# A change to a kernel

A Trainium2 kernel in Tile for eight cores. Each change is traced through the code before it is run; then its result is given, and at the end why.

## The inputs

From the reference program:

~~~python
kernel_name = 'mk_conv_seq_d2_conv_nchw512_r4_beae93'
~~~

The reference program's inputs, by name, type and shape, before any split over the cores:

~~~text
x: bfloat16 [16, 128, 32, 32]
L0_conv_norm_w: bfloat16 [128]
L0_conv_norm_b: bfloat16 [128]
L0_conv_qkv_w: bfloat16 [384, 128]
L0_conv_qkv_b: bfloat16 [384]
L0_conv_proj_w: bfloat16 [128, 128]
L0_conv_proj_b: bfloat16 [128]
L1_conv_norm1_w: bfloat16 [1, 128, 1, 1]
L1_conv_conv_w: bfloat16 [128, 128]
L1_conv_conv_b: bfloat16 [128]
L1_conv_norm2_w: bfloat16 [1, 128, 1, 1]
L1_conv_ffn_w1: bfloat16 [512, 128]
L1_conv_ffn_b1: bfloat16 [512]
L1_conv_ffn_w2: bfloat16 [128, 512]
L1_conv_ffn_b2: bfloat16 [128]
~~~

## The kernel

This version passes the check below.

~~~python
import concourse.bass as bass
import concourse.tile as tile
from concourse import mybir
from concourse.libnrt import (
    PhysicalAddress,
    get_dma_mask_from_physical,
    logical_to_physical_core_id,
)
F32 = mybir.dt.float32
BF16 = mybir.dt.bfloat16
I32 = mybir.dt.int32
ACTF = mybir.ActivationFunctionType
ALU = mybir.AluOpType
ET = mybir.EngineType
C = 128
L = 1024
NIMG = 2
BLOCKS = [(0, 0, 512), (0, 512, 512), (1, 0, 256), (1, 512, 512), (1, 256, 256)]
NB = len(BLOCKS)
NMID = 3
MCOLS = [sum(w for _, _, w in BLOCKS[:b]) for b in range(NMID + 1)]
PIECES = [[(c, 256) for c in range(0, w, 256)] for _, _, w in BLOCKS]
LAG = 2
UG = 3
TAIL = (
    "3A 0E 4V 4N 4O 3B 0e 4n 2E 3b 4L 0F 0S 3C 4l 0G 0T 1E 4R 2F 1e 3D 4r 1F 4A 3E 2S 1S 4B 4b 1G 3e 1T 4C 3F 3S 4D 3G 4E 4F 3T 4S"
)
WARM = (8, 1, 3)
MID_WARM = (6, 4)
WARM_COLS = {False: 768, True: 256}
SAFE = 82944.0
def input_shard_spec():
    return {"x": (("core_a", "core_b", "hbm"), None, None, None)}
def kernel(tc, ins, outs):
    nc = tc.nc
    ins = {k: v[tuple(slice(None) for _ in v.shape)] for k, v in ins.items()}
    out = outs[0][:, :, :, :]
    out_v = out.rearrange("(r i) c h w -> i c r (h w)", i=NIMG)
    x_v = ins["x"].rearrange("i c h w -> i c (h w)")
    from contextlib import ExitStack
    with ExitStack() as es:
        cst = es.enter_context(tc.tile_pool(name="cst", bufs=1))
        stg = es.enter_context(tc.tile_pool(name="stg", bufs=1))
        ppool = es.enter_context(tc.tile_pool(name="pp", bufs=6))
        wk = es.enter_context(tc.tile_pool(name="wk", bufs=2))
        wl = es.enter_context(tc.tile_pool(name="wl", bufs=1))
        fb = es.enter_context(tc.tile_pool(name="fb", bufs=2))
        ps_m = es.enter_context(
            tc.tile_pool(name="ps_m", bufs=2, space=bass.MemoryType.PSUM)
        )
        s_scope = es.enter_context(ExitStack())
        ps_s = s_scope.enter_context(
            tc.tile_pool(name="ps_s", bufs=2, space=bass.MemoryType.PSUM)
        )
        tail = {}
        def misc(shape=(C, 512), dt=F32):
            if tail:
                tail["n"] += 1
                if tail["n"] % 3 == 0:
                    return tail["t"].tile(list(shape), dt, name="misc", tag="t")
            return ps_m.tile(list(shape), dt, name="misc", tag="m")
        def stile():
            return ps_s.tile([C, UG * 512], F32, name="sps", tag="s")
        parts = [(b, k) for b in range(NB) for k in range(len(PIECES[b]))]
        sem_of = {p: a for a, p in enumerate(parts)}
        recv = {(b, k): stg.tile([C, 8, PIECES[b][k][1]], BF16, name=f"recv{b}{k}") for b, k in parts}
        ysb = {(b, k): stg.tile([C, PIECES[b][k][1]], BF16, name=f"ysb{b}{k}") for b, k in parts}
        cc = es.enter_context(
            tc.collective(
                replica_groups=[list(range(8))],
                shared_outs=[r[:] for r in recv.values()],
                sems=len(parts),
            )
        )
        ms = tc.manual_schedule(engines={ET.PE, ET.Activation, ET.DVE, ET.Pool})
        es.enter_context(ms)
        xs = [cst.tile([C, L], BF16, name=f"x{i}") for i in range(NIMG)]
        nc.sync.dma_start(out=xs[0][:, 0:512], in_=x_v[0, :, 0:512])
        nc.scalar.dma_start(out=xs[0][:, 512:1024], in_=x_v[0, :, 512:1024])
        qw_nat = cst.tile([C, 3, C], BF16, name="qw_nat")
        nc.sync.dma_start(
            out=qw_nat[:], in_=ins["L0_conv_qkv_w"].rearrange("(t p) c -> p t c", p=C)
        )
        NV = 11
        vecs = cst.tile([NV, C], BF16, name="vecs")
        vec_srcs = [
            ins["L0_conv_norm_w"],
            ins["L0_conv_norm_b"],
            ins["L0_conv_proj_b"],
            ins["L1_conv_conv_b"],
            ins["L1_conv_ffn_b2"],
            ins["L1_conv_norm1_w"].rearrange("a c h w -> (a c h w)"),
            ins["L1_conv_norm2_w"].rearrange("a c h w -> (a c h w)"),
        ]
        qb_row = cst.tile([1, 3 * C], BF16, name="qb_row")
        nc.scalar.dma_start(out=vecs[0:1, :], in_=vec_srcs[0][None, :])
        nc.sync.dma_start(out=vecs[1:2, :], in_=vec_srcs[1][None, :])
        nc.scalar.dma_start(out=qb_row[:], in_=ins["L0_conv_qkv_b"][None, :])
        nc.scalar.preload_act_table_set("exp_and_others")
        nc.sync.dma_start(out=xs[1][:], in_=x_v[1])
        for i in range(2, 7):
            nc.sync.dma_start(out=vecs[i : i + 1, :], in_=vec_srcs[i][None, :])
        nc.sync.dma_start(
            out=vecs[7:11, :], in_=ins["L1_conv_ffn_b1"].rearrange("(t c) -> t c", c=C)
        )
        pw_nat = cst.tile([C, C], BF16, name="pw_nat")
        nc.sync.dma_start(out=pw_nat[:], in_=ins["L0_conv_proj_w"])
        cw_nat = cst.tile([C, C], BF16, name="cw_nat")
        nc.sync.dma_start(out=cw_nat[:], in_=ins["L1_conv_conv_w"])
        w1_nat = cst.tile([C, 4, C], BF16, name="w1_nat")
        nc.sync.dma_start(
            out=w1_nat[:], in_=ins["L1_conv_ffn_w1"].rearrange("(t p) c -> p t c", p=C)
        )
        w2_nat = cst.tile([C, 4 * C], BF16, name="w2_nat")
        nc.sync.dma_start(out=w2_nat[:], in_=ins["L1_conv_ffn_w2"])
        ident = cst.tile([C, C], BF16, name="ident")
        identf = cst.tile([C, C], F32, name="identf")
        nc.gpsimd.memset(identf[:], 0.0)
        nc.gpsimd.affine_select(
            out=identf[:], in_=identf[:], compare_op=ALU.not_equal, fill=1.0, base=0,
            pattern=[[-1, C]], channel_multiplier=1,
        )
        neg_half = cst.tile([C, 8], F32, name="neg_half")
        nc.gpsimd.memset(neg_half[:], -0.5)
        vT = [[cst.tile([C, 4, 8, 32], BF16, name=f"vT{i}{h}") for h in range(2)] for i in range(NIMG)]
        pw_pad = cst.tile([C, 8, 32], BF16, name="pw_pad")
        mneg = cst.tile([C, 4, 4, 32], BF16, name="mneg")
        for h in range(2):
            nc.gpsimd.memset(vT[0][h][:, :, :, 16:32], 1.0)
        nc.gpsimd.memset(mneg[:], 0.0)
        nc.gpsimd.memset(pw_pad[:], 0.0)
        ones_b = cst.tile([C, C], BF16, name="ones_b")
        nc.vector.memset(ones_b[:], 1.0)
        junk = cst.tile([C, 512], BF16, name="junk")
        nc.vector.memset(junk[:], 0.0)
        mean_col = cst.tile([C, 1], BF16, name="mean_col")
        nc.vector.memset(mean_col[:], 1.0 / C)
        wqT = cst.tile([C, 8, 32], BF16, name="wqT")
        wkT = cst.tile([C, 8, 32], BF16, name="wkT")
        wvT = cst.tile([C, 8, 16], BF16, name="wvT")
        nc.vector.memset(wqT[:], 0.0)
        nc.vector.memset(wkT[:], 0.0)
        brow = cst.tile([1, 3, 8, 32], BF16, name="brow")
        nc.vector.memset(brow[:], 0.0)
        nc.vector.memset(brow[:, 1, :, 16:17], 1.0)
        nc.vector.tensor_copy(ident[:], identf[:])
        gsum = cst.tile([C, 32], F32, name="gsum")
        nc.vector.tensor_reduce(
            out=gsum[:], in_=identf[:].rearrange("p (g k) -> p g k", k=4),
            axis=mybir.AxisListType.X, op=ALU.add,
        )
        gmat = cst.tile([C, 32, 4], F32, name="gmat")
        nc.vector.tensor_scalar(
            out=gmat[:], in0=gsum[:, :, None].to_broadcast([C, 32, 4]),
            scalar1=0.25, scalar2=None, op0=ALU.mult,
        )
        hid = [[cst.tile([C, 512], BF16, name=f"hid{i}{h}") for h in range(2)] for i in range(NIMG)]
        qT = [
            [[cst.tile([C, 512], BF16, name=f"q{i}{g}{h}") for h in range(2)] for g in range(2)]
            for i in range(NIMG)
        ]
        kT = [
            [[cst.tile([C, 512], BF16, name=f"k{i}{g}{h}") for h in range(2)] for g in range(2)]
            for i in range(NIMG)
        ]
        vcol = cst.tile([C, NV], F32, name="vcol")
        bcol = cst.tile([C, 6], F32, name="bcol")
        bvb = cst.tile([C, 2], BF16, name="bvb")
        pbias = cst.tile([C, 1], F32, name="pbias")
        pwT = cst.tile([C, 2, C], BF16, name="pwT")
        cwT = cst.tile([C, C], BF16, name="cwT")
        w1T = cst.tile([C, 4 * C], BF16, name="w1T")
        w2T = cst.tile([C, 4, C], BF16, name="w2T")
        dsel = cst.tile([C, 4], BF16, name="dsel")
        hsel = cst.tile([C, 4], BF16, name="hsel")
        hselh = cst.tile([C, 4], F32, name="hselh")
        NW, NBB, PB, CB, B2, N1W, N2W, B1 = range(8)
        gnt = {}
        def gn_stats(i, h):
            if h == 0:
                gnt[i] = cst.tile([C, 2, 6], F32, name=f"bnst{i}")
            nc.vector.bn_stats(
                out=gnt[i][:, h, :], in_=xs[i][:, 512 * h : 512 * h + 512]
            )
        def gn_mm(i):
            st = gnt[i]
            mv = wk.tile([C, 2], F32, name="mv", tag="mv")
            nc.vector.bn_aggr(out=mv[:], in_=st[:].rearrange("p a b -> p (a b)"))
            nc.vector.scalar_tensor_tensor(
                out=mv[:, 1:2], in0=mv[:, 0:1], scalar=mv[:, 0:1], in1=mv[:, 1:2],
                op0=ALU.mult, op1=ALU.add,
            )
            gnt[i] = mv
        def gn_mm2(i):
            st2 = gnt[i]
            gps = misc((C, 2))
            nc.tensor.matmul(
                gps[:], lhsT=gmat[:].rearrange("p g k -> p (g k)"), rhs=st2[:],
                start=True, stop=True,
            )
            gm = wk.tile([C, 5], F32, name="gm", tag="gm")
            nc.vector.tensor_copy(gm[:, 0:1], gps[:, 0:1])
            nc.vector.tensor_scalar(
                out=gm[:, 2:3], in0=gps[:, 0:1], scalar1=-1.0, scalar2=None, op0=ALU.mult
            )
            nc.vector.tensor_scalar(
                out=gm[:, 1:2], in0=gps[:, 1:2], scalar1=1e-5, scalar2=None, op0=ALU.add
            )
            nc.vector.scalar_tensor_tensor(
                out=gm[:, 3:4], in0=gm[:, 0:1], scalar=gm[:, 2:3], in1=gm[:, 1:2],
                op0=ALU.mult, op1=ALU.add,
            )
            rs = wk.tile([C, 3], F32, name="rs", tag="rs")
            nc.gpsimd.tensor_tensor(
                out=rs[:, 0:1], in0=gm[:, 3:4], in1=neg_half[:, 0:1], op=ALU.pow
            )
            gnt[i] = (gm, rs)
        def gn_mw(i):
            gm, rs = gnt[i]
            nc.vector.tensor_tensor(
                out=gm[:, 4:5], in0=gm[:, 0:1], in1=vcol[:, NW : NW + 1], op=ALU.mult
            )
        def gn_scale(i):
            gm, rs = gnt[i]
            nc.vector.tensor_tensor(
                out=rs[:, 1:2], in0=rs[:, 0:1], in1=vcol[:, NW : NW + 1], op=ALU.mult
            )
            nc.vector.scalar_tensor_tensor(
                out=rs[:, 2:3], in0=rs[:, 0:1], scalar=gm[:, 4:5],
                in1=vcol[:, NBB : NBB + 1], op0=ALU.mult, op1=ALU.subtract,
            )
            for h in range(2):
                nc.vector.tensor_scalar(
                    out=hid[i][h][:],
                    in0=xs[i][:, 512 * h : 512 * h + 512],
                    scalar1=rs[:, 1:2], scalar2=rs[:, 2:3],
                    op0=ALU.mult, op1=ALU.subtract,
                )
                if (i, h) == (0, 0):
                    nc.vector.tensor_copy(bcol[:], sa[:, 128:134])
        def qk_mm(dst_ps, i, s, g, h):
            w = (wqT, wkT)[s]
            nc.tensor.matmul(
                dst_ps,
                lhsT=w[:, 4 * g : 4 * g + 4, :].rearrange("c h k -> c (h k)"),
                rhs=hid[i][h][:], start=True, stop=True,
            )
        def qk_evac(src_ps, i, s, g, h, act=False):
            dst = (qT, kT)[s][i][g][h][:]
            bias = bcol[:, 2 * s + g : 2 * s + g + 1]
            if act:
                nc.scalar.activation(out=dst, in_=src_ps, func=ACTF.Identity, bias=bias)
            else:
                nc.vector.tensor_scalar(
                    out=dst, in0=src_ps, scalar1=bias, scalar2=None, op0=ALU.add,
                )
        def warm_up(sp, cols):
            nc.tensor.matmul(
                sp[:, 0:cols], lhsT=ones_b[:], rhs=junk[:, 0:cols],
                start=True, stop=True,
            )
        wt = stile()
        for r in range(WARM[0]):
            warm_up(wt, 512)
        gn_stats(0, 0)
        gn_stats(0, 1)
        gn_mm(0)
        gn_mm2(0)
        warm_up(wt, 512)
        st = stile()
        tp = st[:, 0:192].bitcast(BF16)
        sa = st[:, 512:1024]
        vps = st[:, 1024:1040].bitcast(BF16)
        nc.tensor.transpose(vps[:, 0:2], vecs[0:2, :], ident[0:2, 0:2])
        for t in range(3):
            nc.tensor.transpose(tp[:, C * t : C * t + C], qw_nat[:, t, :], ident[:])
        tpv = tp.rearrange("c (h k) -> c h k", k=48)
        nc.vector.tensor_copy(vcol[:, 0:2], vps[:, 0:2])
        nc.vector.tensor_copy(wqT[:, :, 0:16], tpv[:, :, 0:16])
        gn_mw(0)
        nc.vector.tensor_copy(wkT[:, :, 0:16], tpv[:, :, 16:32])
        qbv = qb_row[:].rearrange("p (h s k) -> p s h k", s=3, k=16)
        nc.scalar.activation(out=brow[:, :, :, 0:16], in_=qbv, func=ACTF.Copy)
        for s in range(3):
            for g in range(2):
                nc.tensor.matmul(
                    sa[:, 128 + 2 * s + g : 128 + 2 * s + g + 1],
                    lhsT=brow[:, s, 4 * g : 4 * g + 4, :].rearrange("p h k -> p (h k)"),
                    rhs=ones_b[0:1, 0:1],
                    start=True, stop=True,
                )
        for r in range(WARM[1]):
            warm_up(wt, 512)
        gn_scale(0)
        sb = misc()
        sc = misc()
        qk_mm(sb[:], 0, 0, 0, 0)
        qk_mm(sc[:], 0, 1, 0, 0)
        for r in range(WARM[2]):
            warm_up(wt, 512)
        qk_evac(sb[:], 0, 0, 0, 0)
        qk_evac(sc[:], 0, 1, 0, 0, act=True)
        nc.vector.tensor_copy(wvT[:], tpv[:, :, 32:48])
        nc.vector.tensor_reduce(
            out=hselh[:], in_=identf[:].rearrange("p (j k) -> p j k", k=32),
            axis=mybir.AxisListType.X, op=ALU.add,
        )
        nc.vector.tensor_copy(hsel[:], hselh[:])
        nc.vector.tensor_copy(
            dsel[:], identf[:].rearrange("p (j k) -> p j k", k=32)[:, :, 16]
        )
        def f_qk(i, s, g, h):
            ps = misc()
            qk_mm(ps[:], i, s, g, h)
            qk_evac(ps[:], i, s, g, h)
        def f_v(i, half):
            ps = misc()
            for t in range(4):
                nc.tensor.matmul(
                    ps[:, 128 * t : 128 * t + 128],
                    lhsT=hid[i][half][:, 128 * t : 128 * t + 128],
                    rhs=wvT[:].rearrange("c h k -> c (h k)"),
                    start=True, stop=True,
                )
            nc.vector.tensor_copy(
                vT[i][half][:, :, :, 0:16],
                ps[:].rearrange("p (s h k) -> p s h k", s=4, h=8),
            )
        flag = [cst.tile([1, 1], I32, name=f"flag{i}") for i in range(3)]
        sqt = {}
        def f_square(i, s, g, h):
            src = (qT, kT)[s][i][g][h]
            t = wk.tile([C, 512], BF16, name="sq", tag=f"sq{s}{g}{h}", bufs=1)
            nc.vector.tensor_tensor(out=t[:], in0=src[:], in1=src[:], op=ALU.mult)
            sqt[(i, s, g, h)] = t
        kmax = [cst.tile([1, 1], F32, name=f"kmax{i}") for i in range(NIMG)]
        def f_norm(i, halves, keys):
            q = [(i, 0, g, h) for g in range(2) for h in halves]
            k = [(i, 1, g, h) for g in range(2) for h in range(2)] if keys else []
            mc = wk.tile([C, 2], BF16, name="mc", tag="mc")
            for tiles in [q + k] if len(q + k) < 7 else [q, k]:
                ps = misc((C, 16 * len(tiles)))
                for a, tl in enumerate(tiles):
                    for t in range(4):
                        nc.tensor.matmul(
                            ps[:, 16 * a + 4 * t : 16 * a + 4 * t + 4],
                            lhsT=sqt[tl][:, 128 * t : 128 * t + 128],
                            rhs=hsel[:], start=True, stop=True,
                        )
                for c, part in enumerate((q, k)):
                    if part and part[0] in tiles:
                        a = 16 * tiles.index(part[0])
                        nc.vector.tensor_reduce(
                            out=mc[:, c : c + 1], in_=ps[:, a : a + 16 * len(part)],
                            axis=mybir.AxisListType.X, op=ALU.max,
                        )
                if tiles is not k and len(q + k) > 6:
                    yield 1
            yield mc
        def f_flag2(fl, i, mc, keys):
            n = 1 + keys
            ps = misc((1, n, C))
            for s in range(n):
                nc.tensor.matmul(
                    ps[:, s, :], lhsT=mc[:, s : s + 1], rhs=ident[:],
                    start=True, stop=True,
                )
            m2 = wk.tile([1, 2], F32, name="m2", tag="m2")
            nc.vector.tensor_reduce(
                out=m2[:, 0:n], in_=ps[:], axis=mybir.AxisListType.X, op=ALU.max,
            )
            if keys:
                nc.vector.tensor_copy(kmax[i][:], m2[:, 1:2])
            nc.vector.tensor_scalar(
                out=fl[:], in0=m2[:, 0:1], scalar1=kmax[i][:], scalar2=SAFE,
                op0=ALU.mult, op1=ALU.is_le,
            )
        def gen_pro0():
            f_v(0, 0)
            yield 0
            f_qk(0, 1, 0, 1)
            yield 1
            f_qk(0, 0, 1, 0)
            f_square(0, 0, 0, 0)
            f_square(0, 1, 0, 0)
            yield 1
            f_qk(0, 1, 1, 0)
            f_square(0, 1, 0, 1)
            f_square(0, 0, 1, 0)
            yield 1
            f_qk(0, 1, 1, 1)
            f_square(0, 1, 1, 0)
            yield 1
            f_v(0, 1)
            f_square(0, 1, 1, 1)
            yield 1
            (mc,) = f_norm(0, [0], True)
            yield 1
            f_flag2(flag[0], 0, mc, True)
            yield 1
            f_qk(0, 0, 0, 1)
            yield 1
            f_qk(0, 0, 1, 1)
            f_square(0, 0, 0, 1)
            yield 1
            f_square(0, 0, 1, 1)
            yield 2
            (mc,) = f_norm(0, [1], False)
            yield 1
            f_flag2(flag[2], 0, mc, False)
        def gen_w():
            vp = misc((C, 16), BF16)
            nc.tensor.transpose(vp[:, 0:NV], vecs[0:NV, :], ident[0:NV, 0:NV])
            nc.vector.tensor_copy(vcol[:, 2:NV], vp[:, 2:NV])
            nc.vector.tensor_copy(
                pw_pad[:, :, 0:16], pw_nat[:].rearrange("o (h k) -> o h k", k=16)
            )
            yield 1
            pp = misc((C, 2, C), BF16)
            for g in range(2):
                nc.tensor.transpose(
                    pp[:, g, :],
                    pw_pad[:, 4 * g : 4 * g + 4, :].rearrange("o h k -> o (h k)"),
                    ident[:],
                )
            nc.vector.tensor_copy(pwT[:], pp[:])
            nc.vector.tensor_copy(bvb[:], bcol[:, 4:6])
            yield 2
            pb = misc((C, 1))
            for g in range(2):
                nc.tensor.matmul(
                    pb[:], lhsT=pwT[:, g, :], rhs=bvb[:, g : g + 1],
                    start=(g == 0), stop=(g == 1),
                )
            nc.vector.tensor_tensor(
                out=pbias[:], in0=pb[:], in1=vcol[:, PB : PB + 1], op=ALU.add
            )
            yield 1
            cp = misc((C, C), BF16)
            nc.tensor.transpose(cp[:], cw_nat[:], ident[:])
            nc.vector.tensor_copy(cwT[:], cp[:])
            yield 1
            wp = misc((C, 4, C), BF16)
            for t in range(4):
                nc.tensor.transpose(wp[:, t, :], w1_nat[:, t, :], ident[:])
            nc.vector.tensor_scalar(
                out=w1T[:], in0=wp[:].rearrange("c t h -> c (t h)"),
                scalar1=vcol[:, N2W : N2W + 1], scalar2=None, op0=ALU.mult,
            )
            yield 1
            wp2 = misc((C, 4, C), BF16)
            for t in range(4):
                nc.tensor.transpose(wp2[:, t, :], w2_nat[:, C * t : C * t + C], ident[:])
            nc.vector.tensor_copy(w2T[:], wp2[:])
        def gen_img1():
            for h in range(2):
                nc.gpsimd.memset(vT[1][h][:, :, :, 16:32], 1.0)
            gn_stats(1, 0)
            gn_stats(1, 1)
            yield 1
            gn_mm(1)
            yield 1
            gn_mm2(1)
            yield 2
            gn_mw(1)
            gn_scale(1)
            yield 2
            for g in range(2):
                for s in range(2):
                    for h in range(2):
                        f_qk(1, s, g, h)
                        yield 1
                        f_square(1, s, g, h)
                f_v(1, g)
                yield 1
            yield 1
            for mc in f_norm(1, [0, 1], True):
                yield 1
            f_flag2(flag[1], 1, mc, True)
        def put_max(i, parts, sp):
            for g, hf in parts:
                mxs = fb.tile([C, 4, 4, 2], F32, name="mxs", tag="mxs")
                for j in range(4):
                    rows = slice(32 * j, 32 * j + 32)
                    for tt in range(4):
                        for h in range(2):
                            nc.tensor.matmul(
                                sp[:], lhsT=qT[i][g][hf][rows, 128 * tt : 128 * tt + 128],
                                rhs=kT[i][g][h][rows, :], start=True, stop=True,
                            )
                            nc.vector.tensor_reduce(
                                out=mxs[:, tt, j, h : h + 1], in_=sp[:],
                                axis=mybir.AxisListType.X, op=ALU.max,
                            )
                nc.vector.tensor_reduce(
                    out=mneg[:, :, :, 16], in_=mxs[:], axis=mybir.AxisListType.X,
                    op=ALU.max,
                )
                nc.vector.tensor_scalar(
                    out=mneg[:, :, :, 16], in0=mneg[:, :, :, 16], scalar1=-1.0,
                    scalar2=None, op0=ALU.mult,
                )
                for tt in range(4):
                    nc.tensor.matmul(
                        sp[:, 128 * tt : 128 * tt + 128],
                        lhsT=mneg[:, tt].rearrange("p h k -> p (h k)"),
                        rhs=ident[:], start=True, stop=True,
                    )
                qs = qT[i][g][hf][:]
                nc.vector.tensor_tensor(out=qs, in0=sp[:], in1=qs, op=ALU.add)
        def unless_safe(fl, engines):
            safe = nc.values_load(
                fl[:], engines=engines, min_val=0, max_val=1,
                skip_runtime_bounds_check_because="result of a comparison",
            )
            return tc.If(safe == 0, preferred_fallthrough_block=False)
        an_t = {}
        def gen_norm(b, g, pv):
            w = BLOCKS[b][2]
            nt = w // C
            pvs = wk.tile([C, 512], BF16, name="pvs", tag="pvs")
            nc.vector.tensor_copy(pvs[:, 0:w], pv[:, 0:w])
            yield -1
            dps = misc((C, 4, 4))
            for t in range(nt):
                nc.tensor.matmul(
                    dps[:, t, :], lhsT=pvs[:, C * t : C * t + C], rhs=dsel[:],
                    start=True, stop=True,
                )
            rt = wk.tile([C, 4, 4], F32, name="rt", tag="rt")
            nc.vector.reciprocal(rt[:, 0:nt], dps[:, 0:nt])
            rx = wk.tile([C, 4, 4, 32], BF16, name="rx", tag="rx")
            nc.gpsimd.tensor_copy(
                rx[:, 0:nt], rt[:, 0:nt, :, None].to_broadcast([C, nt, 4, 32])
            )
            yield 1
            rb = misc()
            for t in range(nt):
                nc.tensor.matmul(
                    rb[:, C * t : C * t + C],
                    lhsT=rx[:, t].rearrange("p j k -> p (j k)"),
                    rhs=ident[:], start=True, stop=True,
                )
            an = wk.tile([C, 512], BF16, name=f"an{g}", tag=f"an{g}")
            nc.vector.tensor_tensor(
                out=an[:, 0:w], in0=pvs[:, 0:w], in1=rb[:, 0:w], op=ALU.mult
            )
            an_t[(b, g)] = an
            if g == 1:
                yield 1
        def rms(b, src, nm, wcol=None):
            w = BLOCKS[b][2]
            nt = w // C
            sq = wk.tile([C, 512], BF16, name="rsq", tag="rsq")
            yield "cut"
            nc.vector.tensor_tensor(out=sq[:, 0:w], in0=src[:], in1=src[:], op=ALU.mult)
            yield -2
            mp = misc((C, 4))
            for t in range(nt):
                nc.tensor.matmul(
                    mp[:, t : t + 1], lhsT=sq[:, C * t : C * t + C], rhs=mean_col[:],
                    start=True, stop=True,
                )
            me = wk.tile([C, 4], F32, name="me", tag="me")
            nc.vector.tensor_scalar(
                out=me[:, 0:nt], in0=mp[:, 0:nt], scalar1=1e-8, scalar2=None, op0=ALU.add
            )
            rr = wk.tile([C, 4], BF16, name="rr", tag="rr")
            nc.gpsimd.tensor_tensor(
                out=rr[:, 0:nt], in0=me[:, 0:nt], in1=neg_half[:, 0:nt], op=ALU.pow
            )
            yield 1
            rb = misc()
            for t in range(nt):
                nc.tensor.matmul(
                    rb[:, C * t : C * t + C],
                    lhsT=rr[:, t : t + 1].to_broadcast([C, C]),
                    rhs=ident[:], start=True, stop=True,
                )
            if nm == "a" and b < NMID:
                xn = mid_x[:, MCOLS[b] : MCOLS[b] + w]
            else:
                xn = wl.tile([C, w], BF16, name=f"xn{nm}{b}")
            if wcol is None:
                nc.vector.tensor_tensor(out=xn[:], in0=src[:], in1=rb[:, 0:w], op=ALU.mult)
            else:
                nc.vector.scalar_tensor_tensor(
                    out=xn[:], in0=src[:], scalar=wcol, in1=rb[:, 0:w],
                    op0=ALU.mult, op1=ALU.mult,
                )
            rms_out[(b, nm)] = xn
        rms_out = {}
        mid_x = wl.tile([C, MCOLS[NMID]], BF16, name="mid_x")
        mid_h = wl.tile([C, MCOLS[NMID]], BF16, name="mid_h")
        def gen_l1(b):
            i, t0, w = BLOCKS[b]
            pp = misc()
            for g in range(2):
                nc.tensor.matmul(
                    pp[:, 0:w], lhsT=pwT[:, g, :], rhs=an_t[(b, g)][:, 0:w],
                    start=(g == 0), stop=(g == 1),
                )
            x1 = wl.tile([C, w], F32, name=f"x1{b}")
            nc.vector.scalar_tensor_tensor(
                out=x1[:], in0=pp[:, 0:w], scalar=pbias[:], in1=xs[i][:, t0 : t0 + w],
                op0=ALU.add, op1=ALU.add,
            )
            yield from rms(b, x1, "a", vcol[:, N1W : N1W + 1])
            yield "gate"
            if b < NMID:
                h1 = mid_h[:, MCOLS[b] : MCOLS[b] + w]
                if b == 0:
                    nc.scalar.activation(out=mid_h[:], in_=mid_x[:], func=ACTF.Gelu)
            else:
                h1 = wl.tile([C, w], BF16, name=f"h1{b}")
                nc.scalar.activation(
                    out=h1[:], in_=rms_out[(b, "a")][:], func=ACTF.Gelu
                )
            yield 1
            cp = misc()
            if b < 2:
                for _ in range(MID_WARM[b]):
                    warm_up(cp, 512)
            nc.tensor.matmul(cp[:, 0:w], lhsT=cwT[:], rhs=h1[:], start=True, stop=True)
            x2 = wl.tile([C, w], F32, name=f"x2{b}")
            nc.vector.scalar_tensor_tensor(
                out=x2[:], in0=cp[:, 0:w], scalar=vcol[:, CB : CB + 1], in1=x1[:],
                op0=ALU.add, op1=ALU.add,
            )
            yield from rms(b, x2, "b")
            yield "gate"
            xn2 = rms_out[(b, "b")]
            h2 = wl.tile([C, 4, w], BF16, name=f"h2{b}")
            per = 1024 // w
            for t0_ in range(0, 4, per):
                fp = tail["e"].tile([C, 1024], F32, name="fp", tag="e")
                for t in range(per):
                    nc.tensor.matmul(
                        fp[:, w * t : w * t + w],
                        lhsT=w1T[:, C * (t0_ + t) : C * (t0_ + t) + C],
                        rhs=xn2[:], start=True, stop=True,
                    )
                for t in range(per):
                    nc.scalar.activation(
                        out=h2[:, t0_ + t, :], in_=fp[:, w * t : w * t + w],
                        func=ACTF.Gelu, bias=vcol[:, B1 + t0_ + t : B1 + t0_ + t + 1],
                    )
                if t0_ + per < 4:
                    yield "cut"
            yield 2
            for k, (c0, cw) in enumerate(PIECES[b]):
                yp = misc()
                for t in range(4):
                    nc.tensor.matmul(
                        yp[:, 0:cw], lhsT=w2T[:, t, :], rhs=h2[:, t, c0 : c0 + cw],
                        start=(t == 0), stop=(t == 3),
                    )
                nc.vector.scalar_tensor_tensor(
                    out=ysb[b, k][:], in0=yp[:, 0:cw], scalar=vcol[:, B2 : B2 + 1],
                    in1=x2[:, c0 : c0 + cw], op0=ALU.add, op1=ALU.add,
                )
                yield 0
                send(b, k)
                if k + 1 < len(PIECES[b]):
                    yield 0
        def send(b, k):
            i, t0, _ = BLOCKS[b]
            c0, cw = PIECES[b][k]
            cols = slice(t0 + c0, t0 + c0 + cw)
            mine, got, sem = ysb[b, k], recv[b, k], cc.sems[sem_of[b, k]]
            for arm in tc.SwitchCoreId([ET.Pool, ET.SP]):
                rank = arm.logical % 8
                base = arm.logical - rank
                phys = [
                    logical_to_physical_core_id(base + r, arm.node_id_4)
                    for r in range(8)
                ]
                me = arm.pa.phys
                if rank == 0:
                    cc.wait_entry_barrier(synchronizes=[got[:]])
                    nc.sync.dma_start(out=out_v[i, :, 0, cols], in_=mine[:])
                    total = sum(
                        get_dma_mask_from_physical(phys[r], me).bit_count()
                        for r in range(1, 8)
                    )
                    cc.wait_inc(sem, total, acquire=[got[:]])
                    nc.sync.dma_start(out=out_v[i, :, 1:8, cols], in_=got[:, 1:8, :])
                else:
                    pa = PhysicalAddress.from_phys(phys[0], node_id=arm.node_id_4)
                    cc.remote_dma(
                        got[:, rank, :], mine[:],
                        remote_sem=sem, pid=pa.pnc, routing_id=pa.rid,
                        dma_engine_mask=get_dma_mask_from_physical(me, phys[0]),
                    )
        units = [
            (b, g, sg, j)
            for b in range(NB) for g in range(2)
            for sg in range(8 * BLOCKS[b][2] // 512) for j in range(4)
        ]
        cuts = list(range(0, 32, UG)) + list(range(32, len(units) + UG, UG))
        groups = [units[a:z] for a, z in zip(cuts[:-1], cuts[1:])]
        NS = len(groups)
        ptiles = {}
        pvt = {}
        last_step = {}
        for n, grp in enumerate(groups):
            for u in grp:
                last_step[u[0]] = n
        def s_unit(dst, unit):
            b, g, sg, j = unit
            i, t0, w = BLOCKS[b]
            for k in range(512 // w):
                st = sg * (512 // w) + k
                nc.tensor.matmul(
                    dst[:, w * k : w * k + w],
                    lhsT=kT[i][g][st // 4][
                        32 * j : 32 * j + 32, 128 * (st % 4) : 128 * (st % 4) + 128
                    ],
                    rhs=qT[i][g][t0 // 512][32 * j : 32 * j + 32, t0 % 512 : t0 % 512 + w],
                    start=True, stop=True,
                )
        def exp_act(dst, src):
            nc.scalar.activation(out=dst, in_=src, func=ACTF.Exp, scale=0.25)
        def emit_s(n, warm=0):
            sp = stile()
            for c in range(0, warm, 512):
                warm_up(sp[:, c:], min(512, warm - c))
            for u, unit in enumerate(groups[n]):
                s_unit(sp[:, 512 * u : 512 * u + 512], unit)
            pt = ppool.tile([C, UG * 512], BF16, name="pt", tag="pt")
            w = 512 * len(groups[n])
            exp_act(pt[:, 0:w], sp[:, 0:w])
            return pt
        def redo_s(n, pt, sp):
            for u, unit in enumerate(groups[n]):
                s_unit(sp, unit)
                exp_act(pt[:, 512 * u : 512 * u + 512], sp[:])
        def emit_pv(n, pt):
            for u, (b, g, sg, j) in enumerate(groups[n]):
                i, t0, w = BLOCKS[b]
                if (b, g) not in pvt:
                    pvt[(b, g)] = misc()
                pv = pvt[(b, g)]
                for k in range(512 // w):
                    st = sg * (512 // w) + k
                    nc.tensor.matmul(
                        pv[32 * j : 32 * j + 32, 0:w],
                        lhsT=vT[i][st // 4][:, st % 4, 4 * g + j, :],
                        rhs=pt[:, 512 * u + w * k : 512 * u + w * k + w],
                        start=(st == 0), stop=(st == 7),
                        skip_group_check=True,
                    )
                    if (st, j) == (7, 3):
                        post.append((b, g, pv))
        post = []
        fill = {}
        gated = {}
        def add(name, gen, n, prio):
            fill[name] = [gen, n, prio, False]
        def run(name, n):
            f = fill[name]
            r = next(f[0], "end")
            if r == "cut" and not tail:
                r = next(f[0], "end")
            if r == "end":
                del fill[name]
            elif r == "gate":
                gated[name] = fill.pop(name)
            else:
                f[1] = n + (0 if r == "cut" else abs(r))
                f[3] = r != "cut" and r < 0
            return r
        def open_gate(name, n):
            f = gated.pop(name)
            f[1] = n
            f[2] = 1 + name
            fill[name] = f
        def chain(b, g, pv):
            yield from gen_norm(b, g, pv)
            if g == 1:
                yield from gen_l1(b)
        def do_post(n):
            while post:
                b, g, pv = post.pop(0)
                name = b if g == 1 else (b, 0)
                add(name, chain(b, g, pv), n, -1)
                run(name, n)
                if g == 1:
                    fill[name][2] = 5 + b if b < NMID else -2
        def fillers(n, k):
            big = False
            for _ in range(k):
                ready = [(f[2], f[1], nm) for nm, f in fill.items() if f[1] <= n and not f[3]]
                if not ready:
                    break
                nm = min(ready, key=lambda r: r[0:2])[2]
                big = big or nm in ("pro0", "i1") or isinstance(nm, int)
                run(nm, n)
            return big
        def light(n):
            opens = any(u[0:2] not in pvt for u in groups[n - LAG])
            ready = [(f[2], f[1], nm) for nm, f in fill.items() if f[1] <= n and f[3]]
            if ready and not opens:
                run(min(ready, key=lambda r: r[0:2])[2], n)
        IF0 = 8
        QUIET = (IF0, 15, 41, 46)
        G1 = 42
        MID = 62
        add("pro0", gen_pro0(), 0, -2)
        heavy = False
        for n in range(NS):
            ptiles[n] = emit_s(
                n, warm=0 if n in (0, G1 + 1, G1 + 6) else WARM_COLS[heavy]
            )
            heavy = False
            if n > IF0:
                light(n)
            if n >= LAG:
                emit_pv(n - LAG, ptiles.pop(n - LAG))
            if n == IF0:
                with unless_safe(flag[0], [ET.PE, ET.DVE, ET.Activation]):
                    sp = misc()
                    put_max(0, [(0, 0), (1, 0)], sp)
                    for r in range(n + 1):
                        if r in ptiles:
                            redo_s(r, ptiles[r], sp)
                        else:
                            pt = fb.tile([C, UG * 512], BF16, name="rpt", tag="rpt")
                            redo_s(r, pt, sp)
                            emit_pv(r, pt)
            if n == 16:
                with unless_safe(flag[2], [ET.PE, ET.DVE]):
                    put_max(0, [(0, 1), (1, 1)], misc())
            if n == G1:
                assert "i1" not in fill, "i1"
                with unless_safe(flag[1], [ET.PE, ET.DVE]):
                    put_max(1, [(0, 0), (0, 1)], misc())
            if n == G1 + 5:
                with unless_safe(flag[1], [ET.PE, ET.DVE]):
                    put_max(1, [(1, 0), (1, 1)], misc())
            nb = len(post)
            do_post(n)
            if not nb and n not in QUIET:
                heavy = fillers(n, 2 if n in (0, NS - 1) else 1)
            if n == 9:
                add("w", gen_w(), n, 0)
            if n == 10:
                add("i1", gen_img1(), n, -0.5)
            if n == MID:
                assert sorted(gated) == list(range(NMID)), (gated, fill)
                for nm in range(NMID):
                    open_gate(nm, n)
                    run(nm, n)
                    fill[nm][1] = NS
            if n == MID + 2:
                for nm in (0, 1):
                    run(nm, n)
                    fill[nm][1] = n + 1 + 2 * nm
                fill[2][1] = n + 1
        emit_pv(NS - 2, ptiles.pop(NS - 2))
        s_scope.close()
        tail["e"] = es.enter_context(
            tc.tile_pool(name="ps_e", bufs=2, space=bass.MemoryType.PSUM)
        )
        tail["t"] = es.enter_context(
            tc.tile_pool(name="ps_t", bufs=1, space=bass.MemoryType.PSUM)
        )
        tail["n"] = 0
        wt = tail["t"].tile([C, 512], F32, name="wt", tag="w")
        assert not fill, fill
        for tok in TAIL.split():
            if tok[0] == "W":
                for _ in range(int(tok[1:])):
                    warm_up(wt, 512)
                continue
            b = int(tok[0])
            if tok[1] == "V":
                emit_pv(NS - 1, ptiles.pop(NS - 1))
                continue
            if tok[1] == "N":
                do_post(NS)
                continue
            if b in gated:
                open_gate(b, NS)
            run(b, NS)
        assert not fill and not gated, (list(fill), list(gated))
~~~

## The check

Each version is built for the chip and then run in the instruction-level simulator with its race detector on. The run must end, and the outputs must be finite and agree with the reference within bounds. A version can fail by a data race, a semaphore race, a deadlock, NaN or inf, wrong values, a read of memory that it has not written, or a refusal by the build. The simulator fills memory that was never written with NaN and refuses most reads of bytes that still belong to an earlier tile. Tile gives a tile its slot at its first write; tiles of one tag take their slots in the order in which the code first writes them, while other ready work may be reordered; a deadlock over slots is found when the kernel is built. The race detector takes semaphore waits and drains, with what follows from them, as order. Queue order serves between TensorE's matmuls and transposes, except in the row-tile case below; on another engine it does not order a compute instruction's write after an earlier compute instruction's read, whatever the distance. It also counts as data races, when nothing orders them, two engines on one PSUM bank and 32-partition quadrant, reads included; two matmuls from different row tiles of one tiling mode into one bank and quadrant; and two Pool instructions in which different Q7 cores both read or both write the same 16 partitions, the cores being counted from each operand's start partition. A wait on an engine's compute instruction covers its earlier compute instructions. Most reads of SBUF or PSUM bytes last written under another tensor's name are refused, padding included.

## Change 1, to the kernel above

~~~diff
--- before.py
+++ after.py
@@ -23,10 +23,10 @@
 LAG = 2
 UG = 3
 TAIL = (
-    "3A 0E 4V 4N 4O 3B 0e 4n 2E 3b 4L 0F 0S 3C 4l 0G 0T 1E 4R 2F 1e 3D 4r 1F 4A 3E 2S 1S 4B 4b 1G 3e 1T 4C 3F 3S 4D 3G 4E 4F 3T 4S"
+    "3r 4V 3A 4N 1E 4O 3B 1e 4n 3b 0E 4L 1F 0e 1S 3C 4l 1G 2E 1T 4R 0F 3D 4r 2F 0S 4A 2S 3E 4B 4b 0G 3e 0T 4C 3F 4D 3S 3G 4E 3T 4F 4S"
 )
 WARM = (8, 1, 3)
-MID_WARM = (6, 4)
+MID_WARM = (3, 4)
 WARM_COLS = {False: 768, True: 256}
 SAFE = 82944.0
 def input_shard_spec():
@@ -773,7 +773,7 @@
         def open_gate(name, n):
             f = gated.pop(name)
             f[1] = n
-            f[2] = 1 + name
+            f[2] = name - 9
             fill[name] = f
         def chain(b, g, pv):
             yield from gen_norm(b, g, pv)
@@ -786,26 +786,27 @@
                 add(name, chain(b, g, pv), n, -1)
                 run(name, n)
                 if g == 1:
-                    fill[name][2] = 5 + b if b < NMID else -2
+                    fill[name][2] = 5 + b if b < 2 else -2
         def fillers(n, k):
-            big = False
+            big, none = False, True
             for _ in range(k):
-                ready = [(f[2], f[1], nm) for nm, f in fill.items() if f[1] <= n and not f[3]]
+                ready = [(f[2], f[1], nm) for nm, f in fill.items() if f[1] <= n]
                 if not ready:
                     break
                 nm = min(ready, key=lambda r: r[0:2])[2]
                 big = big or nm in ("pro0", "i1") or isinstance(nm, int)
                 run(nm, n)
-            return big
+                none = False
+            return none, big
         def light(n):
             opens = any(u[0:2] not in pvt for u in groups[n - LAG])
             ready = [(f[2], f[1], nm) for nm, f in fill.items() if f[1] <= n and f[3]]
             if ready and not opens:
                 run(min(ready, key=lambda r: r[0:2])[2], n)
         IF0 = 8
-        QUIET = (IF0, 15, 41, 46)
+        QUIET = (IF0, 15, 16, 41, 46, 47)
         G1 = 42
-        MID = 62
+        MID = 70
         add("pro0", gen_pro0(), 0, -2)
         heavy = False
         for n in range(NS):
@@ -813,7 +814,7 @@
                 n, warm=0 if n in (0, G1 + 1, G1 + 6) else WARM_COLS[heavy]
             )
             heavy = False
-            if n > IF0:
+            if n > IF0 and idle:
                 light(n)
             if n >= LAG:
                 emit_pv(n - LAG, ptiles.pop(n - LAG))
@@ -838,10 +839,10 @@
             if n == G1 + 5:
                 with unless_safe(flag[1], [ET.PE, ET.DVE]):
                     put_max(1, [(1, 0), (1, 1)], misc())
-            nb = len(post)
+            idle = not post
             do_post(n)
-            if not nb and n not in QUIET:
-                heavy = fillers(n, 2 if n in (0, NS - 1) else 1)
+            if idle and n not in QUIET:
+                idle, heavy = fillers(n, 2 if n in (0, NS - 1) else 1)
             if n == 9:
                 add("w", gen_w(), n, 0)
             if n == 10:
@@ -867,7 +868,7 @@
         )
         tail["n"] = 0
         wt = tail["t"].tile([C, 512], F32, name="wt", tag="w")
-        assert not fill, fill
+        assert sorted(fill) == [3], fill
         for tok in TAIL.split():
             if tok[0] == "W":
                 for _ in range(int(tok[1:])):
~~~

### Trace

**Step 1. The hunks.**
- `TAIL`, `MID_WARM`: tail order of the chain resumes; three fewer warm-up matmuls in block 0's `cp`.
- `open_gate`: an opened chain gets priority `name - 9`.
- `do_post`: chain 2 gets priority -2 instead of 7.
- `fillers`: also takes entries with `f[3]` set, and returns `(none, big)`.
- `QUIET` gains 16 and 47; `MID` goes from 62 to 70.
- `light` runs only when `idle`; `idle` is False after a post or after a filler ran.
- The assert after the loop expects `[3]`.

No shape, pool or semaphore changes. What moves is emission order, which touches, among others, tags `m`, `pvs`, `rx`, `an0`, `an1`, the flags and the gates.

**Step 2. When each `pv` ends.** There are 256 units. `cuts` has 87 entries, so NS = 86. Group 10 holds units 30 and 31; group 11+m starts at unit 32+3m. A `pv` is posted at its last group + 2:
- (0,0) 12, (0,1) 23
- (1,0) 34, (1,1) 44
- (2,0) 50, (2,1) 55
- (3,0) 66, (3,1) 76
- (4,0) 82

(4,1) is posted in the tail.

**Step 3. Is flag[2] written before the `If` at n=16?** `pro0` makes two calls at n=0, one at each of 1 to 7, then one at 9 and one at 10 (yield 2). `i1` takes 11 and a post takes 12. `pro0` runs `f_norm` at 13 and `f_flag2(flag[2], ...)` at 14. That is in time. `flag[0]` is emitted at n=6, before 8.

**Step 4. Continuing to n=42; is `i1` finished?** At 13 and 14 `idle` is False, so chain (0,0) waits. At 15 (quiet) `idle` becomes True, and `light(16)` makes its second call. At 17 its third call writes `an` under tag `an0`. Then:
- i1 at 18 and 19, w at 20, i1 at 21, w at 22.
- Post (0,1) at 23; chain 0 gets priority 5.
- i1 takes every step from 24 to 33, its ten q/k/v calls.
- Post (1,0) at 34. Chain (1,0), priority -1, runs at 35 and 36; the call at 36 writes the second `an0`.
- i1 at 37, 38, 39 and 40, the last emitting `flag[1]`.

`assert "i1" not in fill` at 42 holds.

**Step 5. From n=41 to n=49.**
- 41 is quiet, so `idle` is True. `light(42)` resumes chain 0 (`dps`, `rt`, `rx`), next ready at 43.
- Fillers: w at 42 and 43.
- Post (1,1) at 44; chain 1 gets priority 6.
- 45: w (priority 0) beats chain 0 (priority 5).
- 46 is quiet. `light(47)` resumes chain 1, and 47 is quiet.
- 48: w's sixth and last call.
- 49: chain 0's third call writes its `an1` and yields 1, so it is ready at 50.

**Step 6. Does the `pvs` written at 44 find a slot?** Of its two slots, (0,1) is live until 49, but (1,0) finished at 36. Before the change, chain 0's third call also came after 44 (at 45), with (1,0) finished at 36. The same out-of-order release was served there, so a freed slot is reused whichever it is. `rx` has (0,1) and (1,1) live at 47, which fit in two. Neither tag blocks.

**Step 7. Does `an0` find a slot at n=52?** `an = wk.tile([C, 512], BF16, name=f"an{g}", tag=f"an{g}")` comes from `wk`, which has bufs=2.
- Post (2,0) at 50 takes the whole step (`idle` False) and sets priority -1.
- 51: ready are (2,0) at -1, chain 0 at 5 and chain 1 at 6, so (2,0) makes its second call.
- 52: (2,0) again, its third call. It emits the `rb` matmuls, then the DVE multiply into a third `an0`.

The first `an0` tile, (0,0), is read by `rhs=an_t[(b, g)][:, 0:w]` in `gen_l1(0)`, which is chain 0's fourth call. The second, (1,0), is read in chain 1's fourth call. Chain 0's fourth call is still not emitted: it became ready at 50 and lost 51 and 52, and `light` could not take it because `idle` is False and its `f[3]` is False. It comes at 53. Both slots therefore still have pending readers when the third tile is first written.

**Step 8. Could the readers run anyway?** PE is under `manual_schedule`, as is DVE. The pending reader is the matmul into `pp = misc()`, tag `m`, two banks.
- One bank is held by `pv` (2,1), opened in group 48 (units 143 to 145) at n=50. Its copy is emitted on DVE at n=55, behind the blocked multiply.
- The other holds `rb` of (2,0), whose only reader is that blocked multiply.

So `pp` waits for `rb`, `rb` waits for the multiply, the multiply waits for an `an0` slot, and that slot waits for `pp`. The cycle closes. Before the change chain 0's third call came at 45 and its fourth at 47, so the slot was free well before 52.

**Step 9. Would a Python assert stop the build earlier?** Onwards:
- 53: chain 0's fourth call. 54: chain 1's third. 55: post (2,1).
- Chain 2 runs at 56, 57, 58, 60 and 61 (gate). Chain 0 runs at 59 and 62 (gate).
- Chain 1 runs at 63, `light(65)` and 69 (gate). Chain (3,0) runs at 66, 67 and 68.

At 70 `gated` is [0, 1, 2], so that assert holds. After 72, chain 0 reaches its second gate at 74, chain 1 at 77 and chain 2 at 79. Chain 3 runs at 80, 81, 83 and 85. Chain (4,0) runs at 84 and, as the second filler call, at 85, where it ends. `fill` is then [3], so that assert holds too. The emission reaches the scheduler, where the slot cycle is met.

**Step 10. Remaining places.** The three removed warm-ups write only `cp`, which the real matmul overwrites with `start=True`, so values do not depend on them. `idle` is set at n=0, before the condition of `light` first reads it at n=9. Gelu over `mid_x` is emitted at 70, after all three gates.

**Step 11. Weighing.** The third `an0` write at n=52, ahead of chain 0's `pp` at n=53, needs a slot that only later work can free, and that work needs the PSUM bank the write itself holds up. This does not depend on timing. No assert, flag or gate fails before it. The forecast is a slot deadlock found when the kernel is built.

Verdict before the run: it deadlocks (chance of passing: 5 in 100).

### Result

The version deadlocked.

~~~text
concourse.bass_interp.DeadlockException: Deadlock detected!
Tile an0_1902 (needed by I-1903, InstTensorTensor from kernel.py::545) is waiting for a slot of tag 'an0' (without tag= or offset=, a tile's tag is its name) of pool 'wk' (bufs=2); all of that tag's slots are held by an0_1275, an0_979.
Tile misc_1920 (needed by I-1921, InstMatmult from kernel.py::599) is waiting for a slot of tag 'm' of pool 'ps_m' (bufs=2); all of that tag's slots are held by misc_1851, misc_1899.
If the tiles on a line above must be live at the same time, raise bufs= for their tag or give some of them another tag.
Core 0, ins I-1922, InstMatmult from kernel.py::599 deadlocked waiting for instruction I-1921, InstMatmult from kernel.py::599 to start in instruction I-1922
Core 0, ins I-1924, InstTensorScalarPtr from kernel.py::604 deadlocked waiting for instruction I-1922, InstMatmult from kernel.py::599 to complete in instruction I-1924
Core 0, ins I-1924, InstTensorScalarPtr from kernel.py::604 deadlocked waiting for instruction I-1903, InstTensorTensor from kernel.py::545 to start in instruction I-1924
Core 0, ins I-1926, InstTensorTensor from kernel.py::556 deadlocked waiting for instruction I-1924, InstTensorScalarPtr from kernel.py::604 to complete in instruction I-1926
Core 0, ins I-1928, InstMatmult from kernel.py::258 deadlocked waiting for instruction I-1922, InstMatmult from kernel.py::599 to start in instruction I-1928
Core 0, ins I-1929, InstMatmult from kernel.py::714 deadlocked waiting for instruction I-1928, InstMatmult from kernel.py::258 to start in instruction I-1929
Core 0, ins I-1930, InstMatmult from kernel.py::714 deadlocked waiting for instruction I-1928, InstMatmult from kernel.py::258 to start in instruction I-1930
Core 0, ins I-1930, InstMatmult from kernel.py::714 deadlocked waiting for instruction I-1929, InstMatmult from kernel.py::714 to start in instruction I-1930
[cut]
~~~

## Trying a fix

Steps 7 and 8 found this fault: an0_1902, needed by I-1903, is the third `an0`, with an0_979 and an0_1275 unread; misc_1920, needed by I-1921, is `pp`, blocked by misc_1851 and misc_1899. A third `an0` slot breaks the cycle and keeps the new order.

~~~diff
--- before.py
+++ after.py
@@ -542,5 +542,5 @@
                     rhs=ident[:], start=True, stop=True,
                 )
-            an = wk.tile([C, 512], BF16, name=f"an{g}", tag=f"an{g}")
+            an = wk.tile([C, 512], BF16, name=f"an{g}", tag=f"an{g}", bufs=3 - g)
             nc.vector.tensor_tensor(
                 out=an[:, 0:w], in0=pvs[:, 0:w], in1=rb[:, 0:w], op=ALU.mult
~~~

The multiply at n=52 finds a free slot, so `rb` is released and `pp` can start. The fourth `an0`, at 68, follows the reads at 53, 58 and 63. Recounted by n, `an1`, `pvs`, `rx`, `rr` and `rsq` never exceed two live tiles; `rsq` is tightest at 72 and 73. The extra slot costs 1 KiB per partition against roughly 170 of 208 KiB. A hidden second fault in the reordered tail is the remaining risk, judged small. Chance of passing: 90 in 100.

The patched version passed the check.

The pass confirms that one more `an0` slot lets the build order every instruction, and no second fault showed in the new tail order; the patched version was not run on a chip. The patch cures the fault for the check. It gives up no part of the change, only 1 KiB per partition; the hunks were tested together, so none is proven alone. `an1`, still at two slots, needed no mending.

## Why change 1 failed

The deciding rule is in the check's text and the message: a tile needs a free slot at its first write, so a slot must not depend on a reader that itself waits for that write. Before the change, chain 0's calls at 45 and 47 put its `pp` reader ahead of the third `an0` write at n=52, and two slots were enough.

On a chip. The build stops while the instructions are being ordered, so no program exists and nothing reaches a chip.

The trace in hindsight. Steps 7 and 8 decided it, and the message confirms both halves: `an0` with both slots held, and the tag `m` slot that the `pp` matmul lacks. The message does not name the roles of the `m` holders, so (2,1)'s `pv` and (2,0)'s `rb` rest on the recount from the code. The pass of the patched version fits that reading. It also settles that the new assert, the flags and the removed warm-ups cause no failure in the check.

To carry over. When a change to priorities or idle rules delays a generator's later calls, replay the emission by hand and count the live tiles of each tag at every first write. Check whether the pending reader itself waits, through a slot of another tag or through a queue, for something that the blocked write is holding up.
